# Layer 0 rewritten as plain fp32 matmuls on 64×64 array tiles, with double-buffered x loads, a new batch layout and unrolled sync and tensor loops

A Trainium2 kernel in raw Bass, reviewed for correctness before it was run.

## The reference

~~~python
import numpy as np
import jax
import jax.numpy as jnp
def _softmax(x, axis=-1):
    return jax.nn.softmax(x, axis=axis)
def _gelu(x):
    return jax.nn.gelu(x, approximate=True)
def _silu(x):
    return jax.nn.silu(x)
def _sigmoid(x):
    return jax.nn.sigmoid(x)
def _layernorm(x, axis=-1, eps=1e-05):
    m = jnp.mean(x, axis=axis, keepdims=True)
    v = jnp.var(x, axis=axis, keepdims=True)
    return (x - m) / jnp.sqrt(v + eps)
def _scatter_add(tgt, idx, src, axis=0):
    return tgt.at[idx].add(src)
def _segment_sum(src, seg, n):
    return jax.ops.segment_sum(src, seg, n)
kernel_name = 'mk_adj_resnorm_d2_adj_r2_678535'
def setup_inputs(seed: int=0):
    np.random.seed(seed)
    _w = jnp.asarray
    def _rec_inputs():
        import jax
        import jax.numpy as jnp
        _gk = jax.random.key(seed)
        x = -9.229e-05 + 0.9999 * jax.random.normal(jax.random.fold_in(_gk, 1), (128, 64, 512), jnp.float32)
        _a = jax.random.bernoulli(jax.random.fold_in(_gk, 2), 0.0625, (64, 64))
        _a = jnp.logical_or(_a, jnp.swapaxes(_a, -1, -2))
        _a = jnp.logical_or(_a, jnp.eye(64, dtype=bool))
        _af = _a.astype(jnp.float32)
        adj = _af
        return (x, adj)
    x, adj = _rec_inputs()
    def _L0_gnn_setup():
        import jax, jax.numpy as jnp
        import numpy as np
        DIM = 199
        K_HOP = 3
        def _khop_support(n, k):
            A = np.eye(n, dtype=np.float64)
            idx = np.arange(n)
            A[idx, (idx + 1) % n] = 1.0
            A[(idx + 1) % n, idx] = 1.0
            S = np.linalg.matrix_power(A, k)
            return (S > 0).astype(np.float32)
        key = jax.random.key(seed)
        kx, kk = jax.random.split(key)
        batch, n, f = (128, DIM, 512)
        x = jax.random.normal(kx, (batch, n, f), dtype=jnp.float32)
        support = jnp.asarray(_khop_support(n, K_HOP))
        limit = float(np.sqrt(6.0 / (n + n)))
        kernel = jax.random.uniform(kk, (n, n), minval=-limit, maxval=limit, dtype=jnp.float32)
        bias = jnp.zeros((f,), dtype=jnp.float32)
        return {'x': x, 'support': support, 'kernel': kernel, 'bias': bias}
    _L0_gnn_all = _L0_gnn_setup()
    _L0_gnn_in = {k: v for k, v in _L0_gnn_all.items() if k in ('bias',)}
    del _L0_gnn_all
    def _L1_gnn_setup():
        import jax, jax.numpy as jnp
        import numpy as np
        EPS = 1e-08
        def _row_stochastic_causal(A, causal_mask):
            A = A * causal_mask
            deg = jnp.maximum(A.sum(axis=-1, keepdims=True), EPS)
            return A / deg
        key = jax.random.key(seed)
        k = jax.random.split(key, 5)
        B, N, D = (4, 1024, 512)
        s = 1.0 / np.sqrt(D)
        h = jax.random.normal(k[0], (B, N, D), dtype=jnp.float32)
        W_lang = jax.random.normal(k[1], (D, D), dtype=jnp.float32) * s
        W_grav = jax.random.normal(k[2], (D, D), dtype=jnp.float32) * s
        W_V = jax.random.normal(k[3], (D, D), dtype=jnp.float32) * s
        W_O = jax.random.normal(k[4], (D, D), dtype=jnp.float32) * s
        causal_mask = jnp.tril(jnp.ones((N, N), dtype=jnp.float32))
        gate_logit = jnp.zeros((), jnp.float32)
        log_sigma = jnp.zeros((), jnp.float32)
        return {'h': h, 'causal_mask': causal_mask, 'W_lang': W_lang, 'W_grav': W_grav, 'W_V': W_V, 'W_O': W_O, 'gate_logit': gate_logit, 'log_sigma': log_sigma}
    _L1_gnn_all = _L1_gnn_setup()
    _L1_gnn_in = {k: v for k, v in _L1_gnn_all.items() if k in ('W_lang', 'W_grav', 'W_V', 'W_O', 'gate_logit', 'log_sigma')}
    del _L1_gnn_all
    return {'x': x, 'adj': adj, 'L0_gnn_bias': _L0_gnn_in['bias'], 'L1_gnn_W_lang': _L1_gnn_in['W_lang'], 'L1_gnn_W_grav': _L1_gnn_in['W_grav'], 'L1_gnn_W_V': _L1_gnn_in['W_V'], 'L1_gnn_W_O': _L1_gnn_in['W_O'], 'L1_gnn_gate_logit': _L1_gnn_in['gate_logit'], 'L1_gnn_log_sigma': _L1_gnn_in['log_sigma']}
def reference(x, adj, L0_gnn_bias, L1_gnn_W_lang, L1_gnn_W_grav, L1_gnn_W_V, L1_gnn_W_O, L1_gnn_gate_logit, L1_gnn_log_sigma):
    import jax
    import jax.numpy as jnp
    def _L0_gnn_ref(x, support, kernel, bias):
        import jax, jax.numpy as jnp
        import numpy as np
        DIM = 199
        K_HOP = 3
        def _khop_support(n, k):
            A = np.eye(n, dtype=np.float64)
            idx = np.arange(n)
            A[idx, (idx + 1) % n] = 1.0
            A[(idx + 1) % n, idx] = 1.0
            S = np.linalg.matrix_power(A, k)
            return (S > 0).astype(np.float32)
        W = support * kernel
        out = jnp.einsum('bnf,nm->bmf', x, W)
        out = out + bias
        return out
    def _L1_gnn_ref(h, causal_mask, W_lang, W_grav, W_V, W_O, gate_logit, log_sigma):
        import jax, jax.numpy as jnp
        import numpy as np
        EPS = 1e-08
        def _row_stochastic_causal(A, causal_mask):
            A = A * causal_mask
            deg = jnp.maximum(A.sum(axis=-1, keepdims=True), EPS)
            return A / deg
        z_l = jnp.einsum('bnd,ed->bne', h, W_lang)
        z_g = jnp.einsum('bnd,ed->bne', h, W_grav)
        v = jnp.einsum('bnd,ed->bne', h, W_V)
        N = h.shape[-2]
        not_eye = 1.0 - jnp.eye(N, dtype=h.dtype)
        zn = z_l / jnp.maximum(jnp.linalg.norm(z_l, axis=-1, keepdims=True), EPS)
        A_l = jnp.maximum(jnp.einsum('bnd,bmd->bnm', zn, zn), 0.0) * not_eye
        sq = jnp.sum(z_g * z_g, axis=-1, keepdims=True)
        d2 = jnp.maximum(sq + jnp.swapaxes(sq, -1, -2) - 2.0 * jnp.einsum('bnd,bmd->bnm', z_g, z_g), 0.0)
        sigma = jnp.exp(log_sigma)
        A_g = jnp.exp(-d2 / (2.0 * sigma * sigma)) * not_eye
        K_l = _row_stochastic_causal(A_l, causal_mask)
        K_g = _row_stochastic_causal(A_g, causal_mask)
        w_l = jax.nn.sigmoid(gate_logit)
        K = w_l * K_l + (1.0 - w_l) * K_g
        out = jnp.einsum('bnm,bmd->bnd', K, v)
        return jnp.einsum('bnd,ed->bne', out, W_O)
    x = _layernorm(x + _L0_gnn_ref(x, adj, adj, L0_gnn_bias), axis=-1)
    x = _layernorm(x + _L1_gnn_ref(x, adj, L1_gnn_W_lang, L1_gnn_W_grav, L1_gnn_W_V, L1_gnn_W_O, L1_gnn_gate_logit, L1_gnn_log_sigma), axis=-1)
    return x
_drawn_inputs = setup_inputs
def setup_inputs(seed=0):
    import zlib
    import numpy as np
    out = dict(_drawn_inputs(seed))
    spreads = {'L0_gnn_bias': (0.0, 0.1)}
    factors = {}
    for name, (base, spread) in spreads.items():
        noise = np.random.default_rng([zlib.crc32(name.encode()), seed]).standard_normal(out[name].shape)
        drawn = base * np.exp(spread * noise) if base else spread * noise
        out[name] = jnp.asarray(drawn.astype(out[name].dtype))
    for name, factor in factors.items():
        out[name] = (out[name] * factor).astype(out[name].dtype)
    return out
~~~

## The kernel before

This version passed the check below.

Parts that the change does not touch are left out, as marked.

~~~python
import concourse.bass as bass
from concourse import mybir
from contextlib import ExitStack
def bass_two_layer_graph_resnorm(
    nc: bass.Bass,
    x: bass.AP,
    adj: bass.AP,
    bias: bass.AP,
    w_lang: bass.AP,
    w_grav: bass.AP,
    w_v: bass.AP,
    w_o: bass.AP,
    gate_logit: bass.AP,
    log_sigma: bass.AP,
    out: bass.AP,
):
    fp32 = mybir.dt.float32
    fp32r = mybir.dt.float32r
    ALU = mybir.AluOpType
    ACT = mybir.ActivationFunctionType
    B, N, D = x.shape
    R = 128
    NP = 4
    NG = B * N // (R * NP)
    DC = D // R
    GT = NP * R
    LN_EPS = 1e-5
    EPS = 1e-8
    L, G = 0, 1
    NBLK = DC * (DC + 1) // 2
    ROW_AT = [i * DC - i * (i - 1) // 2 for i in range(DC)]
    PROJ = [(L, 3), (L, 0), (L, 2), (L, 1), (G, 3), (G, 0), (G, 2), (G, 1)] + [("u", p) for p in range(NP)]
    NPROJ = len(PROJ)
    WARM_UP = 27
    NRING = 3
    NSETUP = 2 * DC + 2 * DC
    assert NG % 2 == 0 and NPROJ % NRING == 0
    def ring_of(k):
        return (NSETUP + k) % NRING
    x_v = x.rearrange("(g p b) n f -> g (b n) p f", p=NP, b=2)
    out_v = out.rearrange("(g p b) n f -> g (b n) p f", p=NP, b=2)
    ctx = ExitStack()
    with ctx:
        def sb(name, shape, dt=fp32):
            return ctx.enter_context(nc.sbuf_tensor(name, shape, dt))
        def pb(name):
            return ctx.enter_context(nc.psum_tensor(name, [R, 512], fp32))
        def sem(name):
            return ctx.enter_context(nc.semaphore(name))
        ident = sb("ident", [R, R])
        off_diag = sb("off_diag", [R, R])
        adj_bd = sb("adj_bd", [R, R])
        mask = sb("mask", [R, R])
        mix = sb("mix", [R, R])
        mix_hi = sb("mix_hi", [R, R], fp32r)
        mix_lo = sb("mix_lo", [R, R], fp32r)
        bias_bc = sb("bias_bc", [R, D])
        gates = sb("gates", [R, 2])
        gate_e = sb("gate_e", [R, 2])
        gate_t = sb("gate_t", [R, 4])
        inv_2s2 = sb("inv_2s2", [R, 1])
        mixw = sb("mixw", [R, 4])
        pow_neg_half = sb("pow_neg_half", [R, 2])
        T_hi = [sb(f"T_hi{s}", [R, NBLK, R], fp32r) for s in (L, G)]
        T_lo = [sb(f"T_lo{s}", [R, NBLK, R], fp32r) for s in (L, G)]
        M_hi = sb("M_hi", [R, DC, D], fp32r)
        M_lo = sb("M_lo", [R, DC, D], fp32r)
        x_sb = sb("x_sb", [R, NP, D])
        x_hi = sb("x_hi", [R, NP, D], fp32r)
        x_lo = sb("x_lo", [R, NP, D], fp32r)
        h_sb = [sb(f"h_sb{i}", [R, NP, D]) for i in range(2)]
        hT_hi = [sb(f"hT_hi{i}", [R, DC, GT], fp32r) for i in range(2)]
        hT_lo = [sb(f"hT_lo{i}", [R, DC, GT], fp32r) for i in range(2)]
        yT_hi = sb("yT_hi", [R, DC, 2, GT], fp32r)
        yT_lo = sb("yT_lo", [R, DC, 2, GT], fp32r)
        u_hi = sb("u_hi", [R, NP, D], fp32r)
        u_lo = sb("u_lo", [R, NP, D], fp32r)
        P_sb = [sb(f"P_sb{q}", [R, 2, 2, R]) for q in range(2)]
        diag_scr = sb("diag_scr", [R, 4, R])
# ... lines 80 to 108 left out
        z_nb = sb("z_nb", [R, NP])
        o_sb = sb("o_sb", [R, NP, D])
        w_raw = [sb("w_raw", [R, DC, D]), o_sb, h_sb[1]]
        yT_w = [t[:, :, :, :].rearrange("p a s t -> p (a s t)") for t in (yT_hi, yT_lo)]
        def half(view, k):
            return view[:, k * DC * D:(k + 1) * DC * D].rearrange("p (c d) -> p c d", c=DC)
        W_hi = [half(yT_w[0], 0), half(yT_w[0], 1), u_hi[:, :, :], hT_hi[1][:, :, :]]
        W_lo = [half(yT_w[1], 0), half(yT_w[1], 1), u_lo[:, :, :], hT_lo[1][:, :, :]]
        ring = [pb(f"ring{i}") for i in range(NRING)]
        bank_x = pb("bank_x")
        bank_k = pb("bank_k")
        bank_p = pb("bank_p")
        bank_pt = pb("bank_pt")
        bank_r = pb("bank_r")
        hT_banks = [bank_x, bank_k, bank_pt, bank_r]
        p_ps = bank_p[:, :].rearrange("r (p s c) -> r p s c", p=2, s=2)
        last_p_ps = bank_x[:, :].rearrange("r (p s c) -> r p s c", p=2, s=2)
        pt_ps = bank_pt[:, :].rearrange("r (p s c) -> r p s c", p=2, s=2)
        row_ps = bank_r[:, 0:2 * R].rearrange("r (p c) -> r p c", p=2)
        kt_ps = bank_pt[:, 0:2 * R].rearrange("r (p c) -> r p c", p=2)
        last_kt_ps = bank_p[:, 0:2 * R].rearrange("r (p c) -> r p c", p=2)
        w_loaded = [sem(f"w_loaded{i}") for i in range(4)]
        adj_zeroed = sem("adj_zeroed")
# ... lines 132 to 135 left out
        pow_ready = sem("pow_ready")
        mix_steps = sem("mix_steps")
        gate_exp = sem("gate_exp")
        gate_steps = sem("gate_steps")
        w_hi_done = sem("w_hi_done")
        w_lo_done = sem("w_lo_done")
        setup_done = sem("setup_done")
        setup_hi = sem("setup_hi")
        setup_split = sem("setup_split")
        x0_loaded = [sem(f"x0_loaded{c}") for c in range(2)]
        x_loaded = sem("x_loaded")
        x0_hi_done = sem("x0_hi_done")
        x_hi_done = sem("x_hi_done")
        x_lo_done = sem("x_lo_done")
        l0_done = sem("l0_done")
        y_added = sem("y_added")
        y_counted = sem("y_counted")
        y_stats = sem("y_stats")
        y_ve_done = sem("y_ve_done")
        y_rs_done = sem("y_rs_done")
        y_scale = sem("y_scale")
        h_ready = sem("h_ready")
        hT_done = sem("hT_done")
# ... lines 159 to 191 left out
        z_rs_done = sem("z_rs_done")
        z_scale = sem("z_scale")
        o_ready = sem("o_ready")
        o_last_ready = sem("o_last_ready")
        stored = [sem(f"stored{p}") for p in range(NP)]
        block = ctx.enter_context(nc.Block())
        def p_bank(g, q):
            return last_p_ps if isinstance(g, int) and g == NG - 1 and q else p_ps
        def out_rows(g):
            return x_sb if isinstance(g, int) and g == NG - 1 else o_sb
        def kt_bank(g):
            return last_kt_ps if isinstance(g, int) and g == NG - 1 else kt_ps
        def parts(hi, lo, hi2, lo2):
            return [(hi, hi2), (hi, lo2), (lo, hi2)]
        def settle(engine):
            engine.nop(nofuse=True)
        @block.sync
        def _(sp):
            sp.dma_start(x_sb[:, 0:2, :], x_v[0][:, 0:2, :]).then_inc(x0_loaded[0], 16)
            sp.wait_ge(adj_zeroed, 1)
            for b in range(2):
                s = slice(b * N, (b + 1) * N)
                sp.dma_start(adj_bd[s, s], adj).then_inc(adj_loaded, 16)
            sp.dma_start(w_raw[0][:, :, :], w_lang.rearrange("(c p) d -> p c d", p=R)).then_inc(w_loaded[0], 16)
            sp.dma_start(bias_bc[:, :], bias.partition_broadcast(R)).then_inc(bias_loaded, 16)
            sp.dma_start(x_sb[:, 2:4, :], x_v[0][:, 2:4, :]).then_inc(x0_loaded[1], 16)
            sp.dma_start(gates[:, 0:1], gate_logit.partition_broadcast(R)).then_inc(gates_loaded, 16)
            sp.dma_start(gates[:, 1:2], log_sigma.partition_broadcast(R)).then_inc(gates_loaded, 16)
            for i, w in ((1, w_grav), (2, w_v)):
                sp.dma_start(w_raw[i][:, :, :], w.rearrange("(c p) d -> p c d", p=R)).then_inc(w_loaded[i], 16)
            sp.wait_ge(w_lo_done, DC)
            sp.dma_start(w_raw[0][:, :, :], w_o.rearrange("(c p) d -> p c d", p=R)).then_inc(w_loaded[3], 16)
            sp.wait_ge(x_lo_done, NP)
            sp.dma_start(x_sb[:, :, :], x_v[1]).then_inc(x_loaded, 16)
            def load(g):
                sp.wait_ge(x_lo_done, NP * g)
                sp.dma_start(x_sb[:, :, :], x_v[g]).then_inc(x_loaded, 16)
            def store(g):
                for p in range(NP):
                    if isinstance(g, int) and g == NG - 1 and p == NP - 1:
                        sp.wait_ge(o_last_ready, 1)
                    else:
                        sp.wait_ge(o_ready, NP * g + p + 1)
                    sp.dma_start(out_v[g][:, p, :], out_rows(g)[:, p, :]).then_inc(stored[p], 16)
            load(2)
            with sp.Fori(1, NG - 2, 1) as g:
                load(g + 2)
                store(g - 1)
            store(NG - 3)
            store(NG - 2)
            store(NG - 1)
            for p in range(NP):
                sp.wait_ge(stored[p], 16 * NG)
        @block.tensor
        def _(pe):
            def layer0(g, q):
                duo = (2 * q, 2 * q + 1)
                pe.wait_ge(x_lo_done, NP * g + 2 * q + 2)
                if q:
                    pe.wait_ge(y_added, NP * g + 2)
                elif not (isinstance(g, int) and g < 2):
                    pe.wait_ge(p_copied, 2 * g - 2)
                for n, (w, r) in enumerate(parts(mix_hi, mix_lo, x_hi, x_lo)):
                    for p in duo:
                        last = pe.matmul((bank_x, bank_p)[p % 2][:, :], w[:, :], r[:, p, :], start=n == 0, stop=n == 2)
                        if n == 2:
                            last.then_inc(l0_done, 1)
            def transpose_h(g, par, p):
                pe.wait_ge(h_ready, NP * g + p + 1)
                if p == 0:
                    pe.wait_ge(y_added, NP * g + 3)
                elif isinstance(g, int) and g < 2:
                    pass
                elif p == 2:
                    pe.wait_ge(kt_split, 2 * g - 2)
                else:
                    pe.wait_ge(z_added, NP * g - NP)
                for c in range(DC):
                    s = slice(c * R, (c + 1) * R)
                    last = pe.transpose(hT_banks[p][:, s], h_sb[par][:, p, s], ident[:, :])
                last.then_inc(hT_done, 1)
            def project(g, par, k):
                kind, j = PROJ[k]
                if k == 0:
                    pe.wait_ge(hT_split, NP * g + NP)
                if isinstance(g, int) and g == 0 and k < NRING:
                    pe.wait_ge(setup_split, NSETUP - NRING + 1 + k)
                else:
                    pe.wait_ge(proj_split, NPROJ * g + k - NRING + 1)
                bank = ring[ring_of(k)]
                if kind == "u":
                    s = slice(j * R, (j + 1) * R)
                    terms = [(a[:, i, s], b[:, i, :]) for i in range(DC)
                             for a, b in parts(hT_hi[par], hT_lo[par], M_hi, M_lo)]
                else:
                    terms = [(a[:, ROW_AT[i] + j - i, :], b[:, i, :]) for i in range(j + 1)
                             for a, b in parts(T_hi[kind], T_lo[kind], hT_hi[par], hT_lo[par])]
                for n, (a, b) in enumerate(terms):
                    last = pe.matmul(bank[:, :], a, b, start=n == 0, stop=n == len(terms) - 1)
                last.then_inc(proj_done, 1)
            def gram(g, par, q):
                pe.wait_ge(proj_split, NPROJ * g + 2 * DC)
                if isinstance(g, int) and g == NG - 1:
                    if not q:
                        pe.wait_ge(p_copied, 2 * g)
                elif q:
                    pe.wait_ge(p_copied, 2 * g + q)
                else:
                    pe.wait_ge(y_added, NP * g + 2 * NP)
                for pp in range(2):
                    s = slice((2 * q + pp) * R, (2 * q + pp + 1) * R)
                    terms = [(a[:, i, s], b[:, i, :, s]) for i in range(DC)
                             for a, b in parts(hT_hi[par], hT_lo[par], yT_hi, yT_lo)]
                    for n, (a, b) in enumerate(terms):
                        last = pe.matmul(p_bank(g, q)[:, pp, :, :], a, b, start=n == 0, stop=n == len(terms) - 1)
                last.then_inc(gram_done, 1)
# ... lines 308 to 322 left out
            def transpose_k(g, q):
                pe.wait_ge(k_done, 2 * g + q + 1)
                if not (isinstance(g, int) and g == NG - 1):
                    pe.wait_ge(s2_done, 2 * g + 2)
                if q:
# ... lines 328 to 331 left out
            def apply_k(g, p):
                pe.wait_ge(kt_split, 2 * g + p // 2 + 1)
                pe.wait_ge(proj_split, NPROJ * g + 2 * DC + p + 1)
                if p == 1:
                    pe.wait_ge(x0_done, 2 * g + 2)
                elif p >= 2:
                    pe.wait_ge(z_added, NP * g + p - 1)
                bank = (bank_k, bank_r)[p % 2]
                for n, (a, b) in enumerate(parts(KT_hi[p // 2], KT_lo[p // 2], u_hi, u_lo)):
                    last = pe.matmul(bank[:, :], a[:, p % 2, :], b[:, p, :], start=n == 0, stop=n == 2)
                last.then_inc(ku_done, 1)
            def step(g, par, tail=True):
                project(g, par, 0)
                if tail:
# ... lines 346 to 360 left out
                if tail:
                    transpose_k(g - 1, 1)
                layer0(g + 1, 0)
                project(g, par, 8)
                if tail:
                    apply_k(g - 1, 2)
                    apply_k(g - 1, 3)
                layer0(g + 1, 1)
                project(g, par, 9)
                project(g, par, 10)
# ... lines 371 to 377 left out
            at = 0
            def setup(cols, terms, split_by=None, split_before=0):
                nonlocal at
                if at >= NRING:
                    pe.wait_ge(setup_split, at - NRING + 1)
                for n, (a, b) in enumerate(terms):
                    if split_by is not None and n % 3 == 0:
                        pe.wait_ge(split_by, split_before + n // 3 + 1)
                    last = pe.matmul(ring[at % NRING][:, 0:cols], a, b, start=n == 0, stop=n == len(terms) - 1)
                last.then_inc(setup_done, 1)
                at += 1
            pe.wait_ge(ident_ready, 2)
            for _ in range(WARM_UP):
                pe.transpose(bank_r[:, 0:R], ident[:, :], ident[:, :])
            pe.wait_ge(mix_steps, 5)
            for s in (L, G):
                layer0(0, s)
                for i in range(DC):
                    setup(D - i * R, [(a[:, e, i * R:(i + 1) * R], b[:, e, i * R:D]) for e in range(DC)
                                      for a, b in parts(W_hi[s], W_lo[s], W_hi[s], W_lo[s])],
                          w_lo_done if i == 0 else None, DC * s)
            pe.wait_ge(w_loaded[3], 16)
            for e in range(DC):
                if e == NRING:
# ... lines 402 to 408 left out
            for p in range(1, NP):
                transpose_h(0, 0, p)
            pe.wait_ge(w_lo_done, 3 * DC)
            for i in range(DC):
                setup(D, [(a[:, e, i * R:(i + 1) * R], b[:, e, :]) for e in range(DC)
                          for a, b in parts(W_hi[2], W_lo[2], W_hi[3], W_lo[3])],
                      setup_split if i == 0 else None, 2 * DC)
            step(0, 0, tail=False)
            step(1, 1)
            with pe.Fori(2, NG - 2, 2) as g:
                step(g, 0)
                step(g + 1, 1)
            step(NG - 2, 0)
            g = NG - 1
            project(g, 1, 0)
            transpose_p(g - 1, 0)
            project(g, 1, 1)
            project(g, 1, 2)
            project(g, 1, 3)
# ... lines 428 to 454 left out
        def proj_dst(k, which):
            kind, j = PROJ[k]
            if kind == "u":
                return (u_hi, u_lo)[which][:, j, :]
            return (yT_hi, yT_lo)[which][:, j, kind, :]
        @block.scalar
        def _(act):
            def copy(dst, src, scale=1.0):
                return act.activation(dst, src, ACT.Copy, scale=scale)
            def split_x(g, c):
                if c == 0:
                    act.wait_ge(x_loaded, 16 * g)
                    act.wait_ge(l0_done, NP * g)
                s = slice(2 * c, 2 * c + 2)
                copy(x_hi[:, s, :], x_sb[:, s, :]).then_inc(x_hi_done, 1)
            def split_x0(c):
                act.wait_ge(x0_loaded[c], 16)
                for p in (2 * c, 2 * c + 1):
                    copy(x_hi[:, p, :], x_sb[:, p, :]).then_inc(x0_hi_done, 1)
            def normalise_h(g, par, p):
                act.wait_ge(y_scale, 2 * g + p // 2 + 1)
                act.activation(h_sb[par][:, p, :], h_sb[par][:, p, :], ACT.Identity, scale=y_rs[:, p:p + 1],
                               bias=y_nb[:, p:p + 1]).then_inc(h_ready, 1)
            def hi_hT(g, par, p):
                act.wait_ge(hT_done, NP * g + p + 1)
                copy(hT_hi[par][:, :, p * R:(p + 1) * R],
                     hT_banks[p][:, :].rearrange("p (c r) -> p c r", c=DC)).then_inc(hT_hi_done, 1)
            def hi_proj(g, k):
                act.wait_ge(proj_done, NPROJ * g + k + 1)
                copy(proj_dst(k, 0), ring[ring_of(k)][:, :]).then_inc(proj_hi, 1)
            def copy_p(g, q):
                act.wait_ge(gram_done, 2 * g + q + 1)
                if not (isinstance(g, int) and g == 0):
                    act.wait_ge(s2_done, 2 * g + q - 1)
                copy(P_sb[q][:, :, :, :], p_bank(g, q)).then_inc(p_copied, 1)
            def exp_g(g, q):
                act.wait_ge(s2_done, 2 * g + q + 1)
                act.activation(E_g[:, :, :], S2[:, :, G, :], ACT.Exp, scale=inv_2s2[:, 0:1]).then_inc(exp_done, 1)
            def scale_l(g, q):
                act.wait_ge(coef_done, 2 * g + q + 1)
                for pp in range(2):
                    last = act.activation(K_l[:, pp, :], X_l[:, pp, :], ACT.Copy, scale=coef[:, pp:pp + 1])
                last.then_inc(kl_done, 1)
            def hi_kt(g, q):
                act.wait_ge(kt_done, 2 * g + q + 1)
                copy(KT_hi[q][:, :, :], kt_bank(g)).then_inc(kt_hi_done, 1)
            def normalise_out(g, p):
                act.wait_ge(z_scale, 2 * g + p // 2 + 1)
                act.activation(out_rows(g)[:, p, :], out_rows(g)[:, p, :], ACT.Identity, scale=z_rs[:, p:p + 1],
                               bias=z_nb[:, p:p + 1]).then_inc(o_ready, 1)
            def step(g, par, tail=True):
                split_x(g + 1, 0)
                split_x(g + 1, 1)
                hi_proj(g, 0)
                hi_proj(g, 1)
                if tail:
                    exp_g(g - 1, 0)
                hi_proj(g, 2)
                if tail:
                    scale_l(g - 1, 0)
                hi_proj(g, 3)
                if tail:
# ... lines 517 to 546 left out
            def hi_weight(i):
                act.wait_ge(w_loaded[i], 16)
                for c in range(DC):
                    copy(W_hi[i][:, c, :], w_raw[i][:, c, :]).then_inc(w_hi_done, 1)
            def hi_row(s, i):
                at = DC * s + i
                act.wait_ge(setup_done, at + 1)
                bank = ring[at % NRING]
                last = copy(T_hi[s][:, ROW_AT[i], :], bank[:, 0:R])
                if i < DC - 1:
                    last = copy(T_hi[s][:, ROW_AT[i] + 1:ROW_AT[i] + DC - i, :],
                                bank[:, R:D - i * R].rearrange("p (b c) -> p b c", c=R), scale=2.0)
                last.then_inc(setup_hi, 1)
            split_x0(0)
            hi_weight(0)
            split_x0(1)
            act.wait_ge(gates_loaded, 32)
            act.activation(gate_e[:, 0:1], gates[:, 0:1], ACT.Exp, scale=-1.0)
            act.activation(gate_e[:, 1:2], gates[:, 1:2], ACT.Exp).then_inc(gate_exp, 1)
            hi_row(L, 0)
            hi_weight(1)
            for i in range(1, DC):
                hi_row(L, i)
            normalise_h(0, 0, 0)
            normalise_h(0, 0, 1)
# ... lines 572 to 576 left out
            def hi_value(dst, at):
                for i in range(DC):
                    act.wait_ge(setup_done, at + i + 1)
                    copy(dst[:, i, :], ring[(at + i) % NRING][:, :]).then_inc(setup_hi, 1)
            hi_value(W_hi[3], 2 * DC)
            for p in range(NP):
# ... lines 583 to 585 left out
            step(1, 1)
            with act.Fori(2, NG - 2, 2) as g:
                step(g, 0)
                step(g + 1, 1)
            step(NG - 2, 0)
            g = NG - 1
            hi_proj(g, 0)
            hi_proj(g, 1)
# ... lines 594 to 624 left out
        def _(dve):
            def add_y(g, par, q):
                for p in (2 * q, 2 * q + 1):
                    dve.wait_ge(l0_done, NP * g + p + 1)
                    dve.tensor_tensor(h_sb[par][:, p, :], (bank_x, bank_p)[p % 2][:, :], bias_bc[:, :],
                                      ALU.add).then_inc(y_added, 1)
            def count_y(g, par, q):
                duo = (2 * q, 2 * q + 1)
                for p in duo:
                    dve.wait_ge(y_added, NP * g + p + 1)
# ... lines 635 to 640 left out
            def lo_hT(g, par, p):
                dve.wait_ge(hT_hi_done, NP * g + p + 1)
                s = slice(p * R, (p + 1) * R)
                dve.tensor_tensor(hT_lo[par][:, :, s], hT_banks[p][:, :].rearrange("p (c r) -> p c r", c=DC),
                                  hT_hi[par][:, :, s], ALU.subtract).then_inc(hT_split, 1)
            def lo_proj(g, k):
                dve.wait_ge(proj_hi, NPROJ * g + k + 1)
                dve.tensor_tensor(proj_dst(k, 1), ring[ring_of(k)][:, :], proj_dst(k, 0),
                                  ALU.subtract).then_inc(proj_split, 1)
            def diagonals(g, q):
                dve.wait_ge(p_copied, 2 * g + q + 1)
                if q:
# ... lines 653 to 706 left out
            def lo_kt(g, q):
                dve.wait_ge(kt_hi_done, 2 * g + q + 1)
                dve.tensor_tensor(KT_lo[q][:, :, :], kt_bank(g), KT_hi[q][:, :, :], ALU.subtract).then_inc(kt_split, 1)
            def add_z_pair(g, par, p):
                dve.wait_ge(ku_done, NP * g + p + 1)
                if not (isinstance(g, int) and g in (0, NG - 1)):
                    dve.wait_ge(stored[p], 16 * g)
                dve.tensor_tensor(out_rows(g)[:, p, :], (bank_k, bank_r)[p % 2][:, :], h_sb[par][:, p, :],
                                  ALU.add).then_inc(z_added, 1)
            def count_z_pair(g, p):
                dve.wait_ge(z_added, NP * g + p + 1)
                dve.bn_stats(z_bn[:, p, :], out_rows(g)[:, p, :]).then_inc(z_counted, 1)
            def gather_z(g, q):
                dve.wait_ge(z_counted, NP * g + 2 * q + 2)
                if isinstance(g, int) and g == NG - 1:
                    dve.wait_ge(z_scale, 2 * g - 1 + q)
                settle(dve)
# ... lines 724 to 733 left out
            def step(g, par, tail=True):
                if tail:
                    diagonals(g - 1, 1)
                lo_proj(g, 0)
                if tail:
# ... lines 739 to 762 left out
                count_y(g + 1, 1 - par, 0)
                lo_proj(g, 8)
                if tail:
                    add_z(g - 1, 1 - par, 1)
                    count_z(g - 1, 1)
                add_y(g + 1, 1 - par, 1)
                count_y(g + 1, 1 - par, 1)
                lo_proj(g, 9)
                lo_proj(g, 10)
                diagonals(g, 0)
                lo_hT(g + 1, 1 - par, 0)
                lo_hT(g + 1, 1 - par, 1)
                lo_proj(g, 11)
                lo_hT(g + 1, 1 - par, 2)
                lo_hT(g + 1, 1 - par, 3)
            dve.wait_ge(ident_ready, 2)
            dve.tensor_scalar(off_diag[:, :], ident[:, :], -1.0, 1.0, ALU.mult, ALU.add).then_inc(mix_steps, 1)
            dve.wait_ge(adj_loaded, 32)
            dve.tensor_tensor(mix[:, :], adj_bd[:, :], adj_bd[:, :], ALU.mult).then_inc(mix_steps, 1)
            dve.wait_ge(mix_steps, 2)
            dve.tensor_tensor(mix[:, :], mix[:, :], ident[:, :], ALU.add).then_inc(mix_steps, 1)
            dve.wait_ge(mix_steps, 3)
            dve.tensor_copy(mix_hi[:, :], mix[:, :]).then_inc(mix_steps, 1)
            dve.wait_ge(mix_steps, 4)
            dve.tensor_tensor(mix_lo[:, :], mix[:, :], mix_hi[:, :], ALU.subtract).then_inc(mix_steps, 1)
            def lo_weight(i, first, end):
                for c in range(first, end):
                    dve.wait_ge(w_hi_done, DC * i + c + 1)
                    dve.tensor_tensor(W_lo[i][:, c, :], w_raw[i][:, c, :], W_hi[i][:, c, :],
                                      ALU.subtract).then_inc(w_lo_done, 1)
            def lo_row(s, i):
                at = DC * s + i
                dve.wait_ge(setup_hi, at + 1)
                bank = ring[at % NRING]
                first = ROW_AT[i]
                last = dve.tensor_tensor(T_lo[s][:, first, :], bank[:, 0:R], T_hi[s][:, first, :], ALU.subtract)
                if i < DC - 1:
                    b = slice(first + 1, first + DC - i)
                    last = dve.scalar_tensor_tensor(
                        T_lo[s][:, b, :], bank[:, R:D - i * R].rearrange("p (b c) -> p b c", c=R), 2.0,
                        T_hi[s][:, b, :], ALU.mult, ALU.subtract)
                last.then_inc(setup_split, 1)
            def split_x0(c):
                for p in (2 * c, 2 * c + 1):
                    dve.wait_ge(x0_hi_done, p + 1)
                    dve.tensor_tensor(x_lo[:, p, :], x_sb[:, p, :], x_hi[:, p, :], ALU.subtract).then_inc(x_lo_done, 1)
            split_x0(0)
            dve.tensor_tensor(mask[:, :], adj_bd[:, :], off_diag[:, :], ALU.mult).then_inc(mix_steps, 1)
            lo_weight(0, 0, DC)
            split_x0(1)
            dve.wait_ge(bias_loaded, 16)
            add_y(0, 0, 0)
            lo_row(L, 0)
            count_y(0, 0, 0)
            lo_weight(1, 0, 2)
            lo_row(L, 1)
            lo_weight(1, 2, DC)
            lo_row(L, 2)
            lo_row(L, 3)
# ... lines 822 to 838 left out
            def lo_value(hi, lo, at):
                for i in range(DC):
                    dve.wait_ge(setup_hi, at + i + 1)
                    dve.tensor_tensor(lo[:, i, :], ring[(at + i) % NRING][:, :], hi[:, i, :],
                                      ALU.subtract).then_inc(setup_split, 1)
            lo_value(W_hi[3], W_lo[3], 2 * DC)
            for p in range(NP):
# ... lines 846 to 848 left out
            step(1, 1)
            with dve.Fori(2, NG - 2, 2) as g:
                step(g, 0)
                step(g + 1, 1)
            step(NG - 2, 0)
            g = NG - 1
            diagonals(g - 1, 1)
            lo_proj(g, 0)
            similarities(g - 1, 0)
# ... lines 858 to 873 left out
            count_z(g - 1, 0)
            diagonals(g, 0)
            count_z_pair(g - 1, 2)
            add_p(g, 0)
            diagonals(g, 1)
            weigh(g, 0)
            coefficients(g, 0)
# ... lines 881 to 900 left out
            count_z_pair(g, 3)
            gather_z(g, 1)
            dve.wait_ge(z_scale, 2 * g + 2)
            settle(dve)
            last_rows = out_rows(g)[:, NP - 1, :]
            dve.tensor_scalar(last_rows, last_rows, z_rs[:, NP - 1:NP], z_nb[:, NP - 1:NP], ALU.mult,
                              ALU.add).then_inc(o_last_ready, 1)
        @block.gpsimd
        def _(pool):
            def split_x(g, p):
                pool.wait_ge(x_hi_done, 2 * g + p // 2 - 1)
                pool.tensor_tensor(x_lo[:, p, :], x_sb[:, p, :], x_hi[:, p, :], ALU.subtract).then_inc(x_lo_done, 1)
            def scale_of(stats, ve_done, rs_done, scale, mv, ve, nm, rs, nb, d, q):
                pq = slice(2 * q, 2 * q + 2)
                pool.wait_ge(stats, d + 1)
                settle(pool)
                pool.tensor_scalar(ve[:, pq], mv[:, pq, 1], LN_EPS, None, ALU.add).then_inc(ve_done, 1)
                pool.wait_ge(ve_done, d + 1)
                pool.tensor_tensor(rs[:, pq], ve[:, pq], pow_neg_half[:, :], ALU.pow).then_inc(rs_done, 1)
                pool.tensor_scalar(nm[:, pq], mv[:, pq, 0], -1.0, None, ALU.mult).then_inc(rs_done, 1)
                pool.wait_ge(rs_done, 2 * d + 2)
                pool.tensor_tensor(nb[:, pq], nm[:, pq], rs[:, pq], ALU.mult).then_inc(scale, 1)
            def scale_y(g, q):
                scale_of(y_stats, y_ve_done, y_rs_done, y_scale, y_mv, y_ve, y_nm, y_rs, y_nb, 2 * g + q, q)
            def scale_z(g, q):
                scale_of(z_stats, z_ve_done, z_rs_done, z_scale, z_mv, z_ve, z_nm, z_rs, z_nb, 2 * g + q, q)
            def columns(g, q):
                d = 2 * g + q
                pool.wait_ge(sq_done, d + 1)
                settle(pool)
                pool.tensor_scalar(sq_floor[q][:, :], sq[q][:, L, :], EPS * EPS, None, ALU.max).then_inc(floor_done, 1)
                pool.wait_ge(floor_done, d + 1)
                pool.tensor_tensor(inv_norm[q][:, :], sq_floor[q][:, :], pow_neg_half[:, :],
                                   ALU.pow).then_inc(cols_ready, 1)
                pool.tensor_scalar(sq_eps[q][:, :], sq_floor[q][:, :], 2 * EPS, None, ALU.mult).then_inc(sq_eps_done, 1)
                pool.wait_ge(cols_ready, d + 1)
                pool.wait_ge(sq_eps_done, d + 1)
                pool.tensor_tensor(floors[q][:, 0:2], sq_eps[q][:, :], inv_norm[q][:, :],
                                   ALU.mult).then_inc(floors_ready, 1)
            def step(g, tail=True):
                if tail:
                    columns(g - 1, 1)
                for p in range(NP):
                    split_x(g + 1, p)
                for q in range(2):
                    if tail:
                        scale_z(g - 1, q)
                    scale_y(g + 1, q)
                columns(g, 0)
            pool.memset(adj_bd[:, :], 0.0).then_inc(adj_zeroed, 1)
            pool.memset(ident[:, :], 0.0).then_inc(ident_ready, 1)
            pool.wait_ge(ident_ready, 1)
            pool.affine_select(out=ident[:, :], in_=ident[:, :], compare_op=ALU.not_equal, fill=1.0, base=0,
                               pattern=[[-1, R]], channel_multiplier=1).then_inc(ident_ready, 1)
            pool.memset(pow_neg_half[:, :], -0.5)
            pool.memset(floors[0][:, 2:4], EPS)
            pool.memset(floors[1][:, 2:4], EPS).then_inc(pow_ready, 1)
            pool.wait_ge(pow_ready, 1)
            for q in range(2):
                scale_y(0, q)
            step(0, tail=False)
            step(1)
            with pool.Fori(2, NG - 2, 1) as g:
                step(g)
            step(NG - 2)
            g = NG - 1
            columns(g - 1, 1)
            scale_z(g - 1, 0)
# ... lines 969 to 971 left out
            for q in range(2):
                pool.wait_ge(o_ready, NP * (g - 1) + 2 * q + 2)
                scale_z(g, q)
_INS = ['x', 'adj', 'L0_gnn_bias', 'L1_gnn_W_lang', 'L1_gnn_W_grav', 'L1_gnn_W_V', 'L1_gnn_W_O', 'L1_gnn_gate_logit',
        'L1_gnn_log_sigma']
_OUTS = [((128, 64, 512), 'float32')]
def kernel(**inputs):
    import numpy as _np
    import concourse.bacc as _bacc
    from concourse import mybir as _mybir
    from concourse.bass_utils import run_bass_kernel_spmd as _run
    nc = _bacc.Bacc("TRN2", target_bir_lowering=False, num_devices=1)
    arrays, args = {}, []
    for name in _INS:
        a = _np.ascontiguousarray(inputs[name])
        arrays[f"in_{name}_dram"] = a
        args.append(nc.dram_tensor(f"in_{name}_dram", a.shape, _mybir.dt.from_np(a.dtype), kind="ExternalInput").ap())
    for i, (shape, dtype) in enumerate(_OUTS):
        dt = _mybir.dt.from_np(_np.dtype(dtype))
        args.append(nc.dram_tensor(f"out_{i}_dram", shape, dt, kind="ExternalOutput").ap())
    bass_two_layer_graph_resnorm(nc, *args)
    r = _run(nc, [arrays], core_ids=[0])
    got = tuple(r.results[0][f"out_{i}_dram"] for i in range(len(_OUTS)))
    return got[0]
~~~

## The change

Layer 0 no longer splits x and the mixing matrix into high and low fp32r parts. It multiplies the fp32 x rows directly by each 64×64 diagonal block of `mix`, running four tiles of the PE array per call. This frees the scalar, vector and gpsimd engines from the x split, and two x buffers let the load of a group run ahead of the group in use. The batch order in SBUF is rearranged to suit the tiles, and the sync and tensor loops become Python loops so the buffer can be picked by `g % 2`.

~~~diff
--- before.py
+++ after.py
@@ -36,10 +36,10 @@
     NSETUP = 2 * DC + 2 * DC
     assert NG % 2 == 0 and NPROJ % NRING == 0
     def ring_of(k):
         return (NSETUP + k) % NRING
-    x_v = x.rearrange("(g p b) n f -> g (b n) p f", p=NP, b=2)
-    out_v = out.rearrange("(g p b) n f -> g (b n) p f", p=NP, b=2)
+    x_v = x.rearrange("(g a t) n f -> g a n t f", a=2, t=NP)
+    out_v = out.rearrange("(g a h c) n f -> g a h (c n) f", a=2, h=2, c=2)
     ctx = ExitStack()
     with ctx:
         def sb(name, shape, dt=fp32):
             return ctx.enter_context(nc.sbuf_tensor(name, shape, dt))
@@ -51,10 +51,8 @@
         off_diag = sb("off_diag", [R, R])
         adj_bd = sb("adj_bd", [R, R])
         mask = sb("mask", [R, R])
         mix = sb("mix", [R, R])
-        mix_hi = sb("mix_hi", [R, R], fp32r)
-        mix_lo = sb("mix_lo", [R, R], fp32r)
         bias_bc = sb("bias_bc", [R, D])
         gates = sb("gates", [R, 2])
         gate_e = sb("gate_e", [R, 2])
         gate_t = sb("gate_t", [R, 4])
@@ -64,11 +62,9 @@
         T_hi = [sb(f"T_hi{s}", [R, NBLK, R], fp32r) for s in (L, G)]
         T_lo = [sb(f"T_lo{s}", [R, NBLK, R], fp32r) for s in (L, G)]
         M_hi = sb("M_hi", [R, DC, D], fp32r)
         M_lo = sb("M_lo", [R, DC, D], fp32r)
-        x_sb = sb("x_sb", [R, NP, D])
-        x_hi = sb("x_hi", [R, NP, D], fp32r)
-        x_lo = sb("x_lo", [R, NP, D], fp32r)
+        x_sb = [sb(f"x_sb{i}", [R, NP, D]) for i in range(2)]
         h_sb = [sb(f"h_sb{i}", [R, NP, D]) for i in range(2)]
         hT_hi = [sb(f"hT_hi{i}", [R, DC, GT], fp32r) for i in range(2)]
         hT_lo = [sb(f"hT_lo{i}", [R, DC, GT], fp32r) for i in range(2)]
         yT_hi = sb("yT_hi", [R, DC, 2, GT], fp32r)
@@ -143,11 +139,8 @@
         setup_hi = sem("setup_hi")
         setup_split = sem("setup_split")
         x0_loaded = [sem(f"x0_loaded{c}") for c in range(2)]
         x_loaded = sem("x_loaded")
-        x0_hi_done = sem("x0_hi_done")
-        x_hi_done = sem("x_hi_done")
-        x_lo_done = sem("x_lo_done")
         l0_done = sem("l0_done")
         y_added = sem("y_added")
         y_counted = sem("y_counted")
         y_stats = sem("y_stats")
@@ -197,45 +190,47 @@
         block = ctx.enter_context(nc.Block())
         def p_bank(g, q):
             return last_p_ps if isinstance(g, int) and g == NG - 1 and q else p_ps
         def out_rows(g):
-            return x_sb if isinstance(g, int) and g == NG - 1 else o_sb
+            return x_sb[0] if isinstance(g, int) and g == NG - 1 else o_sb
         def kt_bank(g):
             return last_kt_ps if isinstance(g, int) and g == NG - 1 else kt_ps
         def parts(hi, lo, hi2, lo2):
             return [(hi, hi2), (hi, lo2), (lo, hi2)]
         def settle(engine):
             engine.nop(nofuse=True)
         @block.sync
         def _(sp):
-            sp.dma_start(x_sb[:, 0:2, :], x_v[0][:, 0:2, :]).then_inc(x0_loaded[0], 16)
+            def load_x(g, done, t=slice(0, NP)):
+                for a in range(2):
+                    sp.dma_start(x_sb[g % 2][a * N:(a + 1) * N, t, :], x_v[g][a][:, t, :]).then_inc(done, 16)
+            load_x(0, x0_loaded[0], slice(0, 2))
             sp.wait_ge(adj_zeroed, 1)
             for b in range(2):
                 s = slice(b * N, (b + 1) * N)
                 sp.dma_start(adj_bd[s, s], adj).then_inc(adj_loaded, 16)
             sp.dma_start(w_raw[0][:, :, :], w_lang.rearrange("(c p) d -> p c d", p=R)).then_inc(w_loaded[0], 16)
             sp.dma_start(bias_bc[:, :], bias.partition_broadcast(R)).then_inc(bias_loaded, 16)
-            sp.dma_start(x_sb[:, 2:4, :], x_v[0][:, 2:4, :]).then_inc(x0_loaded[1], 16)
+            load_x(0, x0_loaded[1], slice(2, 4))
             sp.dma_start(gates[:, 0:1], gate_logit.partition_broadcast(R)).then_inc(gates_loaded, 16)
             sp.dma_start(gates[:, 1:2], log_sigma.partition_broadcast(R)).then_inc(gates_loaded, 16)
             for i, w in ((1, w_grav), (2, w_v)):
                 sp.dma_start(w_raw[i][:, :, :], w.rearrange("(c p) d -> p c d", p=R)).then_inc(w_loaded[i], 16)
             sp.wait_ge(w_lo_done, DC)
             sp.dma_start(w_raw[0][:, :, :], w_o.rearrange("(c p) d -> p c d", p=R)).then_inc(w_loaded[3], 16)
-            sp.wait_ge(x_lo_done, NP)
-            sp.dma_start(x_sb[:, :, :], x_v[1]).then_inc(x_loaded, 16)
+            load_x(1, x_loaded)
             def load(g):
-                sp.wait_ge(x_lo_done, NP * g)
-                sp.dma_start(x_sb[:, :, :], x_v[g]).then_inc(x_loaded, 16)
+                sp.wait_ge(l0_done, NP * g - NP)
+                load_x(g, x_loaded)
             def store(g):
                 for p in range(NP):
                     if isinstance(g, int) and g == NG - 1 and p == NP - 1:
                         sp.wait_ge(o_last_ready, 1)
                     else:
                         sp.wait_ge(o_ready, NP * g + p + 1)
-                    sp.dma_start(out_v[g][:, p, :], out_rows(g)[:, p, :]).then_inc(stored[p], 16)
+                    sp.dma_start(out_v[g][p % 2][p // 2], out_rows(g)[:, p, :]).then_inc(stored[p], 16)
             load(2)
-            with sp.Fori(1, NG - 2, 1) as g:
+            for g in range(1, NG - 2):
                 load(g + 2)
                 store(g - 1)
             store(NG - 3)
             store(NG - 2)
@@ -243,20 +238,23 @@
             for p in range(NP):
                 sp.wait_ge(stored[p], 16 * NG)
         @block.tensor
         def _(pe):
-            def layer0(g, q):
-                duo = (2 * q, 2 * q + 1)
-                pe.wait_ge(x_lo_done, NP * g + 2 * q + 2)
-                if q:
+            def layer0(g, h):
+                if g == 0:
+                    pe.wait_ge(x0_loaded[h], 32)
+                else:
+                    pe.wait_ge(x_loaded, 32 * g)
+                if h:
                     pe.wait_ge(y_added, NP * g + 2)
-                elif not (isinstance(g, int) and g < 2):
+                elif g >= 2:
                     pe.wait_ge(p_copied, 2 * g - 2)
-                for n, (w, r) in enumerate(parts(mix_hi, mix_lo, x_hi, x_lo)):
-                    for p in duo:
-                        last = pe.matmul((bank_x, bank_p)[p % 2][:, :], w[:, :], r[:, p, :], start=n == 0, stop=n == 2)
-                        if n == 2:
-                            last.then_inc(l0_done, 1)
+                for c in range(2):
+                    for a in range(2):
+                        rows, cols = slice(a * N, (a + 1) * N), slice(c * N, (c + 1) * N)
+                        last = pe.matmul((bank_x, bank_p)[a][cols, :], mix[rows, rows], x_sb[g % 2][rows, 2 * h + c, :],
+                                         start=True, stop=True, tile_position=(a * N, c * N))
+                last.then_inc(l0_done, 2)
             def transpose_h(g, par, p):
                 pe.wait_ge(h_ready, NP * g + p + 1)
                 if p == 0:
                     pe.wait_ge(y_added, NP * g + 3)
@@ -388,9 +386,9 @@
                 at += 1
             pe.wait_ge(ident_ready, 2)
             for _ in range(WARM_UP):
                 pe.transpose(bank_r[:, 0:R], ident[:, :], ident[:, :])
-            pe.wait_ge(mix_steps, 5)
+            pe.wait_ge(mix_steps, 3)
             for s in (L, G):
                 layer0(0, s)
                 for i in range(DC):
                     setup(D - i * R, [(a[:, e, i * R:(i + 1) * R], b[:, e, i * R:D]) for e in range(DC)
@@ -414,9 +412,9 @@
                           for a, b in parts(W_hi[2], W_lo[2], W_hi[3], W_lo[3])],
                       setup_split if i == 0 else None, 2 * DC)
             step(0, 0, tail=False)
             step(1, 1)
-            with pe.Fori(2, NG - 2, 2) as g:
+            for g in range(2, NG - 2, 2):
                 step(g, 0)
                 step(g + 1, 1)
             step(NG - 2, 0)
             g = NG - 1
@@ -460,18 +458,8 @@
         @block.scalar
         def _(act):
             def copy(dst, src, scale=1.0):
                 return act.activation(dst, src, ACT.Copy, scale=scale)
-            def split_x(g, c):
-                if c == 0:
-                    act.wait_ge(x_loaded, 16 * g)
-                    act.wait_ge(l0_done, NP * g)
-                s = slice(2 * c, 2 * c + 2)
-                copy(x_hi[:, s, :], x_sb[:, s, :]).then_inc(x_hi_done, 1)
-            def split_x0(c):
-                act.wait_ge(x0_loaded[c], 16)
-                for p in (2 * c, 2 * c + 1):
-                    copy(x_hi[:, p, :], x_sb[:, p, :]).then_inc(x0_hi_done, 1)
             def normalise_h(g, par, p):
                 act.wait_ge(y_scale, 2 * g + p // 2 + 1)
                 act.activation(h_sb[par][:, p, :], h_sb[par][:, p, :], ACT.Identity, scale=y_rs[:, p:p + 1],
                                bias=y_nb[:, p:p + 1]).then_inc(h_ready, 1)
@@ -502,10 +490,8 @@
                 act.wait_ge(z_scale, 2 * g + p // 2 + 1)
                 act.activation(out_rows(g)[:, p, :], out_rows(g)[:, p, :], ACT.Identity, scale=z_rs[:, p:p + 1],
                                bias=z_nb[:, p:p + 1]).then_inc(o_ready, 1)
             def step(g, par, tail=True):
-                split_x(g + 1, 0)
-                split_x(g + 1, 1)
                 hi_proj(g, 0)
                 hi_proj(g, 1)
                 if tail:
                     exp_g(g - 1, 0)
@@ -556,11 +542,9 @@
                 if i < DC - 1:
                     last = copy(T_hi[s][:, ROW_AT[i] + 1:ROW_AT[i] + DC - i, :],
                                 bank[:, R:D - i * R].rearrange("p (b c) -> p b c", c=R), scale=2.0)
                 last.then_inc(setup_hi, 1)
-            split_x0(0)
             hi_weight(0)
-            split_x0(1)
             act.wait_ge(gates_loaded, 32)
             act.activation(gate_e[:, 0:1], gates[:, 0:1], ACT.Exp, scale=-1.0)
             act.activation(gate_e[:, 1:2], gates[:, 1:2], ACT.Exp).then_inc(gate_exp, 1)
             hi_row(L, 0)
@@ -768,24 +752,20 @@
                 add_y(g + 1, 1 - par, 1)
                 count_y(g + 1, 1 - par, 1)
                 lo_proj(g, 9)
                 lo_proj(g, 10)
-                diagonals(g, 0)
                 lo_hT(g + 1, 1 - par, 0)
                 lo_hT(g + 1, 1 - par, 1)
                 lo_proj(g, 11)
                 lo_hT(g + 1, 1 - par, 2)
                 lo_hT(g + 1, 1 - par, 3)
+                diagonals(g, 0)
             dve.wait_ge(ident_ready, 2)
             dve.tensor_scalar(off_diag[:, :], ident[:, :], -1.0, 1.0, ALU.mult, ALU.add).then_inc(mix_steps, 1)
             dve.wait_ge(adj_loaded, 32)
             dve.tensor_tensor(mix[:, :], adj_bd[:, :], adj_bd[:, :], ALU.mult).then_inc(mix_steps, 1)
             dve.wait_ge(mix_steps, 2)
             dve.tensor_tensor(mix[:, :], mix[:, :], ident[:, :], ALU.add).then_inc(mix_steps, 1)
-            dve.wait_ge(mix_steps, 3)
-            dve.tensor_copy(mix_hi[:, :], mix[:, :]).then_inc(mix_steps, 1)
-            dve.wait_ge(mix_steps, 4)
-            dve.tensor_tensor(mix_lo[:, :], mix[:, :], mix_hi[:, :], ALU.subtract).then_inc(mix_steps, 1)
             def lo_weight(i, first, end):
                 for c in range(first, end):
                     dve.wait_ge(w_hi_done, DC * i + c + 1)
                     dve.tensor_tensor(W_lo[i][:, c, :], w_raw[i][:, c, :], W_hi[i][:, c, :],
@@ -801,16 +781,10 @@
                     last = dve.scalar_tensor_tensor(
                         T_lo[s][:, b, :], bank[:, R:D - i * R].rearrange("p (b c) -> p b c", c=R), 2.0,
                         T_hi[s][:, b, :], ALU.mult, ALU.subtract)
                 last.then_inc(setup_split, 1)
-            def split_x0(c):
-                for p in (2 * c, 2 * c + 1):
-                    dve.wait_ge(x0_hi_done, p + 1)
-                    dve.tensor_tensor(x_lo[:, p, :], x_sb[:, p, :], x_hi[:, p, :], ALU.subtract).then_inc(x_lo_done, 1)
-            split_x0(0)
             dve.tensor_tensor(mask[:, :], adj_bd[:, :], off_diag[:, :], ALU.mult).then_inc(mix_steps, 1)
             lo_weight(0, 0, DC)
-            split_x0(1)
             dve.wait_ge(bias_loaded, 16)
             add_y(0, 0, 0)
             lo_row(L, 0)
             count_y(0, 0, 0)
@@ -906,11 +880,8 @@
             dve.tensor_scalar(last_rows, last_rows, z_rs[:, NP - 1:NP], z_nb[:, NP - 1:NP], ALU.mult,
                               ALU.add).then_inc(o_last_ready, 1)
         @block.gpsimd
         def _(pool):
-            def split_x(g, p):
-                pool.wait_ge(x_hi_done, 2 * g + p // 2 - 1)
-                pool.tensor_tensor(x_lo[:, p, :], x_sb[:, p, :], x_hi[:, p, :], ALU.subtract).then_inc(x_lo_done, 1)
             def scale_of(stats, ve_done, rs_done, scale, mv, ve, nm, rs, nb, d, q):
                 pq = slice(2 * q, 2 * q + 2)
                 pool.wait_ge(stats, d + 1)
                 settle(pool)
@@ -939,10 +910,8 @@
                                    ALU.mult).then_inc(floors_ready, 1)
             def step(g, tail=True):
                 if tail:
                     columns(g - 1, 1)
-                for p in range(NP):
-                    split_x(g + 1, p)
                 for q in range(2):
                     if tail:
                         scale_z(g - 1, q)
                     scale_y(g + 1, q)
~~~

## The check

The check is the build for the chip, then a run in the instruction-level simulator with its race detector on. The run must end, and the outputs must be finite and agree with the reference within bounds. The ways it can end:

A. it passes
B. a data race: two accesses to the same memory (SBUF, PSUM or DRAM) that nothing orders, a PSUM bank conflict among them
C. a semaphore race: a wait that different increments can meet, or an increment or clear that is not ordered with a wait and can change what the wait sees
D. deadlock or hang: instructions wait on each other for ever, whether the build finds the cycle, the simulator stops, or the run times out
E. NaN or inf turns up in an output or on the way
F. wrong values: finite, but they differ from the reference by more than the check allows
G. a read of memory that was never written or still holds another tile's data, or an access out of bounds
H. the build refuses the kernel: no space, an operand or instruction that the hardware rules do not allow, or a check of the builder such as low-precision accumulation
I. the chip stops the program with an error

## The review, before the run

**Layout: safe.** `x_v` places batch 8g+4a+t at rows a·64.. and slot t. `layer0` sends slot 2h+c of half a to bank a, rows c·64... `add_y` therefore stores p=2h+a, which holds batches 8g+4a+2h+c. `out_v[g][p % 2][p // 2]` is [a][h] with rows (c n), so it matches. `mix[rows, rows]` is the diagonal block, and lhsT.T @ rhs gives the reference's sum over n.

**PSUM: safe.** Row tile a writes only `(bank_x, bank_p)[a]`. Two row tiles never share a bank, and the two column tiles of a bank lie in different quadrants, which the Trainium skill's PSUM page allows. Each matmul is its own start/stop group. Bank reuse is still guarded by `y_added` at 4g+2 and `p_copied` at 2g-2.

**`l0_done`: counts agree.** Each half adds 2 on its last matmul, and `add_y` asks for 4g+p+1. PE is the only writer. An increment of 2 on a compute instruction is unusual, a small build risk. The `tile_position` argument with fp32 operands carries a similar one.

**x buffers, reuse: safe.** `load(g)` waits for `l0_done` ≥ 4g-4, the end of `layer0(g-2)`, the last reader of `x_sb[g % 2]`. `out_rows(15)` is `x_sb[0]`, last read by `layer0(14)`. DVE has already seen that finish through `add_y(14)`.

**Group 0 loads: safe.** `x0_loaded[h]` gets two DMAs of 16 and is waited at 32, with a separate semaphore per half.

**`x_loaded`: least trusted.** One semaphore serves all of groups 1 to 15, two DMAs of 16 per group. `layer0(g)` waits `pe.wait_ge(x_loaded, 32 * g)`.

- In the old version, `load(g)` waited for `x_lo_done` ≥ 4g, so group g-1 was already loaded and consumed. Only one load was in flight.
- Now `load(g)` needs only `layer0(g-2)`. Nothing makes it wait for `load(g-1)` to land or for PE's wait at 32(g-1).
- Example: `load_x(1, x_loaded)` is issued, then `load(2)` goes out once `l0_done` reaches 4, from `layer0(0)`. PE's wait for 32 comes later, inside `step(0)`. The 32 can include early increments from group 2, a=0, while group 1, a=1 is still landing in `x_sb[1]`.
- `store(g-4)` sits between `load(g-1)` and `load(g)` on sync. It waits for `o_ready`, which depends on older groups, so it does not close the gap.

The Trainium skill's DMA page says completion is not FIFO per issuing engine and that two DMAs in flight must not share a counted semaphore. The rest of the kernel follows that rule with `w_loaded[i]`, `stored[p]` and `x0_loaded[c]`. In simulated time the earlier load will very likely have landed, so values would be right. The ordering is not proven, though, and a race detector should object to the wait. Two semaphores indexed by `g % 2` would close it.

**`mix_steps`.** The total falls from 6 to 4, and PE's wait moves from 5 to 3, which covers the finished `mix`. A wait at 5 or 6 in an unshown part would hang. None is visible, and readers of `mask` on DVE can be ordered through `w_lo_done` → PE → `setup_hi`.

**`diagonals(g, 0)` moved to the end of the DVE step.** It feeds `columns(g, 0)`, which is last in the pool step and follows `scale_y(g + 1, q)`. `gram(g, 1)` needs `p_copied`, not the diagonals. No cycle was found in the visible code.

**Orderings lost with the x split.** `y_rs` reuse is covered by `lo_hT` → `y_stats`. `z_rs` reuse is covered by `stored[p]`, and in the last group by the explicit `o_ready` wait.

**Numerics and space: safe.** Plain fp32 replaces a three-term split, and SBUF use shrinks by about 9 KiB per partition.

A 0.22, B 0.06, C 0.57, D 0.05, E 0.01, F 0.01, G 0.01, H 0.06, I 0.01

Forecast: C.

## The result

The version failed with a semaphore race.

~~~text
SemaphoreRace: PE (I-563) waits for semaphore $120 x_loaded >= 32, which can be met by SP (I-67) (incremented it to 16), SP (I-68) (incremented it to 32) and also by SP (I-70) (incremented it to 48), SP (I-71) (incremented it to 64): on hardware the wait may pass after either.
~~~

## The repair

A later version passed the same check. Against the failing version:

~~~diff
--- before.py
+++ after.py
@@ -133,19 +133,19 @@
         mix_steps = sem("mix_steps")
         gate_exp = sem("gate_exp")
         gate_steps = sem("gate_steps")
         w_hi_done = sem("w_hi_done")
         w_lo_done = sem("w_lo_done")
         setup_done = sem("setup_done")
         setup_hi = sem("setup_hi")
         setup_split = sem("setup_split")
         x0_loaded = [sem(f"x0_loaded{c}") for c in range(2)]
-        x_loaded = sem("x_loaded")
+        x_loaded = [sem(f"x_loaded{i}") for i in range(2)]
         l0_done = sem("l0_done")
         y_added = sem("y_added")
         y_counted = sem("y_counted")
         y_stats = sem("y_stats")
         y_ve_done = sem("y_ve_done")
         y_rs_done = sem("y_rs_done")
         y_scale = sem("y_scale")
         h_ready = sem("h_ready")
         hT_done = sem("hT_done")
@@ -211,22 +211,22 @@
             sp.dma_start(w_raw[0][:, :, :], w_lang.rearrange("(c p) d -> p c d", p=R)).then_inc(w_loaded[0], 16)
             sp.dma_start(bias_bc[:, :], bias.partition_broadcast(R)).then_inc(bias_loaded, 16)
             load_x(0, x0_loaded[1], slice(2, 4))
             sp.dma_start(gates[:, 0:1], gate_logit.partition_broadcast(R)).then_inc(gates_loaded, 16)
             sp.dma_start(gates[:, 1:2], log_sigma.partition_broadcast(R)).then_inc(gates_loaded, 16)
             for i, w in ((1, w_grav), (2, w_v)):
                 sp.dma_start(w_raw[i][:, :, :], w.rearrange("(c p) d -> p c d", p=R)).then_inc(w_loaded[i], 16)
             sp.wait_ge(w_lo_done, DC)
             sp.dma_start(w_raw[0][:, :, :], w_o.rearrange("(c p) d -> p c d", p=R)).then_inc(w_loaded[3], 16)
-            load_x(1, x_loaded)
+            load_x(1, x_loaded[1])
             def load(g):
                 sp.wait_ge(l0_done, NP * g - NP)
-                load_x(g, x_loaded)
+                load_x(g, x_loaded[g % 2])
             def store(g):
                 for p in range(NP):
                     if isinstance(g, int) and g == NG - 1 and p == NP - 1:
                         sp.wait_ge(o_last_ready, 1)
                     else:
                         sp.wait_ge(o_ready, NP * g + p + 1)
                     sp.dma_start(out_v[g][p % 2][p // 2], out_rows(g)[:, p, :]).then_inc(stored[p], 16)
             load(2)
             for g in range(1, NG - 2):
@@ -237,19 +237,19 @@
             store(NG - 1)
             for p in range(NP):
                 sp.wait_ge(stored[p], 16 * NG)
         @block.tensor
         def _(pe):
             def layer0(g, h):
                 if g == 0:
                     pe.wait_ge(x0_loaded[h], 32)
                 else:
-                    pe.wait_ge(x_loaded, 32 * g)
+                    pe.wait_ge(x_loaded[g % 2], 32 * ((g + 1) // 2))
                 if h:
                     pe.wait_ge(y_added, NP * g + 2)
                 elif g >= 2:
                     pe.wait_ge(p_copied, 2 * g - 2)
                 for c in range(2):
                     for a in range(2):
                         rows, cols = slice(a * N, (a + 1) * N), slice(c * N, (c + 1) * N)
                         last = pe.matmul((bank_x, bank_p)[a][cols, :], mix[rows, rows], x_sb[g % 2][rows, 2 * h + c, :],
                                          start=True, stop=True, tile_position=(a * N, c * N))
~~~

## Why

**The lines.** The failing version counts every load from group 1 onwards on one semaphore, `x_loaded = sem("x_loaded")`. Each load is two DMAs of 16, issued by `load_x`. PE waits with `pe.wait_ge(x_loaded, 32 * g)`. The next load's own guard is `sp.wait_ge(l0_done, NP * g - NP)`.

**The count.** `x_loaded` starts at 0 and group 0 uses `x0_loaded`. The increments to 16 and 32 in the message are therefore the two DMAs of `load_x(1, x_loaded)`. Those to 48 and 64 are the two DMAs of `load(2)`. The only waits for 32 on `x_loaded` are in `layer0(1, 0)` and `layer0(1, 1)`, both issued inside `step(0, 0, tail=False)`. The message does not say which of the two it names.

**What was free to overlap.** `load(2)` waits for `l0_done` >= 4, which the two halves of `layer0(0, ...)` supply in the setup phase, before `step(0)`. Those halves wait on `x0_loaded`, never on `x_loaded`. So SP may issue group 2 while group 1 is in flight and PE has not reached its wait for 32. Four DMAs can then be adding to one count. A mixture of partial completions from the two groups that adds up to 32 meets the wait without group 1 being complete.

**Why the old form was ordered.** There `load(g)` waited for `x_lo_done` >= 4g. That required group g-1 to have been split, and ACT's split had already waited for `16 * (g - 1)` on `x_loaded`. One load was in flight at a time. The second x buffer relaxed the buffer rule correctly to "two groups back", but the semaphore still needed "one group back".

**Later groups.** By reading, the same gap exists for the waits of groups 1 to 14. `load(g + 1)` needs only `layer0(g - 1)`, and from g = 3 the `store(g - 3)` before it depends on older results. Group 15 has no load after it. The run names only the first wait.

**The repair.** It makes one semaphore per buffer: `x_loaded = [sem(f"x_loaded{i}") for i in range(2)]`. Loads increment `x_loaded[g % 2]`, and PE waits for `32 * ((g + 1) // 2)`. The targets are 32, 32, 64, 64 for groups 1 to 4. Odd groups use semaphore 1, and even groups from 2 use semaphore 0.

The next load on the same semaphore is group g+2. It waits for `l0_done` >= 4g+4, which is reached only when both halves of `layer0(g)` have finished. Both had already waited for group g's full count. Each target can therefore be met only by the loads it is meant for. This is a cure, because the existing buffer guard now orders the semaphore too.

**What is not involved.** The batch layout, `tile_position`, `last.then_inc(l0_done, 2)`, the lower `mix_steps` target and the moved `diagonals(g, 0)` are untouched by the repair, and the repaired version passed. The two DMAs within one load may still share a semaphore, since the wait asks for their full sum.

**Not settled.** The run does not show whether the early wait ever passed on incomplete data, or what the output values were.

## On a chip

It could do harm on a chip: PE could pass the wait while part of group 1 is still missing from `x_sb[1]`, and layer 0 would multiply bytes that are not yet that group's x. This rests on the Trainium skill's DMA page, which says completion is not FIFO per issuing engine and reports stale reads measured on trn2 when two DMAs in flight shared one semaphore. How often the timing of this kernel would expose it is shown nowhere.

## The review in hindsight

The review was right, and its example is the pair of loads the tool names. The deciding step compared what each version's `load(g)` waits for: "Now `load(g)` needs only `layer0(g-2)`. Nothing makes it wait for `load(g-1)` to land". It then looked for another ordering through the stores on SP and closed that path. Its proposed fix, two semaphores indexed by `g % 2`, is the one in the repair.

One statement is too broad. It says that "two DMAs in flight must not share a counted semaphore" and cites `x0_loaded[c]` as following that rule. Each `x0_loaded[c]` in fact receives two DMAs that can be in flight together. That is sound because the wait at 32 asks for all of them. The fault here is a wait for a partial sum while increments beyond that sum can already arrive.

The remark that values would very likely be right in simulated time is not confirmed or refuted by the run.

## What to carry to other kernels

When a buffer is doubled so that loads run ahead, check the load's semaphore as well as the buffer. A guard of "two groups back" keeps the buffer in use from being overwritten, but a single running count needs the next load held until its issuer has waited for the previous one to land in full, or until the reader's wait for the previous one has passed. For each DMA wait, list every increment that can arrive before it and ask whether a mixture other than the intended one reaches the target. One semaphore per buffer slot made each target exact here, because the slot's reuse wait is met only after the reader has waited for that semaphore's full count; check that this holds for each slot.
